# Input prefetch order, its arrival semaphores and a staging slot, with the place of the second weight transpose and one vector setup block

A Trainium2 kernel in raw Bass, reviewed for correctness before it was run.

## The reference

~~~python
import numpy as np
import jax
import jax.numpy as jnp
def _softmax(x, axis=-1):
    return jax.nn.softmax(x, axis=axis)
def _gelu(x):
    return jax.nn.gelu(x, approximate=True)
def _silu(x):
    return jax.nn.silu(x)
def _sigmoid(x):
    return jax.nn.sigmoid(x)
def _layernorm(x, axis=-1, eps=1e-05):
    m = jnp.mean(x, axis=axis, keepdims=True)
    v = jnp.var(x, axis=axis, keepdims=True)
    return (x - m) / jnp.sqrt(v + eps)
def _scatter_add(tgt, idx, src, axis=0):
    return tgt.at[idx].add(src)
def _segment_sum(src, seg, n):
    return jax.ops.segment_sum(src, seg, n)
kernel_name = 'mk_conv_seq_d2_conv_nchw16_r2_356d16'
def setup_inputs(seed: int=0):
    np.random.seed(seed)
    _w = jnp.asarray
    def _rec_inputs():
        import jax
        import jax.numpy as jnp
        _gk = jax.random.key(seed)
        x = -7.109e-05 + 0.9999 * jax.random.normal(jax.random.fold_in(_gk, 1), (1, 16, 1024, 1024), jnp.float32)
        return x
    x = _rec_inputs()
    def _L0_conv_setup():
        import jax, jax.numpy as jnp
        import numpy as np
        EPS = 1e-06
        key = jax.random.key(seed)
        k0, k1, k2 = jax.random.split(key, 3)
        B, H, S, MW = (1, 16, 1024, 32)
        x = jax.random.normal(k0, (B, H, S, S), dtype=jnp.float32)
        W1 = jax.random.normal(k1, (1, MW), dtype=jnp.float32)
        b1 = jnp.zeros((MW,), dtype=jnp.float32)
        W2 = jax.random.normal(k2, (MW, H), dtype=jnp.float32) * (1.0 / np.sqrt(MW))
        b2 = jnp.zeros((H,), dtype=jnp.float32)
        c = jnp.float32(0.1)
        L_multiplier = jnp.float32(1.0)
        init_L = jnp.float32(512.0)
        return {'x': x, 'W1': W1, 'b1': b1, 'W2': W2, 'b2': b2, 'c': c, 'L_multiplier': L_multiplier, 'init_L': init_L}
    _L0_conv_all = _L0_conv_setup()
    _L0_conv_in = {k: v for k, v in _L0_conv_all.items() if k in ('W1', 'b1', 'W2', 'b2', 'c', 'L_multiplier', 'init_L')}
    del _L0_conv_all
    def _L1_conv_setup():
        import jax, jax.numpy as jnp
        import numpy as np
        B, N, T, S = (1, 16, 1024, 1024)
        G, I = (1, 2)
        M = N // G
        key = jax.random.key(seed)
        ks = jax.random.split(key, 8)
        return {'inputs': jax.random.normal(ks[0], (B, N, T, S), dtype=jnp.float32), 'qw1': jax.random.normal(ks[1], (B, T, G, I, M), dtype=jnp.float32) * 0.05, 'qw2': jax.random.normal(ks[2], (B, T, G, I, M), dtype=jnp.float32) * 0.05, 'kw1': jax.random.normal(ks[3], (B, S, G, I, M), dtype=jnp.float32) * 0.05, 'kw2': jax.random.normal(ks[4], (B, S, G, I, M), dtype=jnp.float32) * 0.05, 'qdd': jax.random.normal(ks[5], (B, T, G, M), dtype=jnp.float32) * 0.05, 'kdd': jax.random.normal(ks[6], (B, S, G, M), dtype=jnp.float32) * 0.05, 'w': jax.random.normal(ks[7], (G, M, M), dtype=jnp.float32) * 0.02}
    _L1_conv_all = _L1_conv_setup()
    _L1_conv_in = {k: v for k, v in _L1_conv_all.items() if k in ('qw1', 'qw2', 'kw1', 'kw2', 'qdd', 'kdd', 'w')}
    del _L1_conv_all
    return {'x': x, 'L0_conv_W1': _L0_conv_in['W1'], 'L0_conv_b1': _L0_conv_in['b1'], 'L0_conv_W2': _L0_conv_in['W2'], 'L0_conv_b2': _L0_conv_in['b2'], 'L0_conv_c': _L0_conv_in['c'], 'L0_conv_L_multiplier': _L0_conv_in['L_multiplier'], 'L0_conv_init_L': _L0_conv_in['init_L'], 'L1_conv_qw1': _L1_conv_in['qw1'], 'L1_conv_qw2': _L1_conv_in['qw2'], 'L1_conv_kw1': _L1_conv_in['kw1'], 'L1_conv_kw2': _L1_conv_in['kw2'], 'L1_conv_qdd': _L1_conv_in['qdd'], 'L1_conv_kdd': _L1_conv_in['kdd'], 'L1_conv_w': _L1_conv_in['w']}
def reference(x, L0_conv_W1, L0_conv_b1, L0_conv_W2, L0_conv_b2, L0_conv_c, L0_conv_L_multiplier, L0_conv_init_L, L1_conv_qw1, L1_conv_qw2, L1_conv_kw1, L1_conv_kw2, L1_conv_qdd, L1_conv_kdd, L1_conv_w):
    import jax
    import jax.numpy as jnp
    def _L0_conv_ref(x, W1, b1, W2, b2, c, L_multiplier, init_L):
        import jax, jax.numpy as jnp
        import numpy as np
        EPS = 1e-06
        S = x.shape[-1]
        idx = jnp.arange(S)
        rel = jnp.tril(idx[:, None] - idx[None, :]).astype(jnp.float32)
        threshold = jnp.abs(L_multiplier * init_L)
        pos = jnp.maximum(rel.max(axis=-1), threshold)[:, None]
        nd = jnp.log(jnp.abs(c * rel) + 1.0) / (jnp.log(jnp.abs(c * pos) + 1.0) + EPS)
        nd = nd.astype(x.dtype)
        h = jax.nn.relu(nd[..., None] * W1[0] + b1)
        bias = jnp.einsum('qkm,mh->qkh', h, W2) + b2
        return x + bias.transpose(2, 0, 1)[None]
    def _L1_conv_ref(inputs, qw1, qw2, kw1, kw2, qdd, kdd, w):
        import jax, jax.numpy as jnp
        import numpy as np
        B, N, T, S = (1, 16, 1024, 1024)
        G, I = (1, 2)
        M = N // G
        b, n, t, s = inputs.shape
        g, m = (w.shape[0], w.shape[1])
        x = inputs.reshape(b, g, m, t, s)
        wi = w + jnp.eye(m, dtype=w.dtype)
        ret = jnp.einsum('BGMTS,GMN->BGNTS', x, wi)
        hq = jnp.einsum('BGMTS,BTGIM->BGITS', x, qw1)
        ret = ret + jnp.einsum('BGITS,BTGIM->BGMTS', hq, qw2)
        hk = jnp.einsum('BGMTS,BSGIM->BGITS', x, kw1)
        ret = ret + jnp.einsum('BGITS,BSGIM->BGMTS', hk, kw2)
        ret = ret + jnp.einsum('BGMTS,BTGM->BGMTS', x, qdd)
        ret = ret + jnp.einsum('BGMTS,BSGM->BGMTS', x, kdd)
        return ret.reshape(b, n, t, s)
    def _gn(v, G=8, eps=1e-05):
        B_, C_, H_, W_ = v.shape
        g = v.reshape(B_, G, C_ // G, H_, W_)
        m = jnp.mean(g, axis=(2, 3, 4), keepdims=True)
        s = jnp.var(g, axis=(2, 3, 4), keepdims=True)
        return ((g - m) / jnp.sqrt(s + eps)).reshape(v.shape)
    def _ln_c(v, eps=1e-06):
        m = jnp.mean(v, axis=1, keepdims=True)
        s = jnp.var(v, axis=1, keepdims=True)
        return (v - m) / jnp.sqrt(s + eps)
    def _ln_t(v, eps=1e-05):
        m = jnp.mean(v, axis=-1, keepdims=True)
        s = jnp.var(v, axis=-1, keepdims=True)
        return (v - m) / jnp.sqrt(s + eps)
    def _to_tokens(v):
        B_, C_, H_, W_ = v.shape
        return v.reshape(B_, C_, H_ * W_).transpose(0, 2, 1)
    def _from_tokens(t, like):
        B_, C_, H_, W_ = like.shape
        return t.transpose(0, 2, 1).reshape(B_, C_, H_, W_)
    x = _L0_conv_ref(x, L0_conv_W1, L0_conv_b1, L0_conv_W2, L0_conv_b2, L0_conv_c, L0_conv_L_multiplier, L0_conv_init_L)
    x = _L1_conv_ref(x, L1_conv_qw1, L1_conv_qw2, L1_conv_kw1, L1_conv_kw2, L1_conv_qdd, L1_conv_kdd, L1_conv_w)
    return x
_drawn_inputs = setup_inputs
def setup_inputs(seed=0):
    import zlib
    import numpy as np
    out = dict(_drawn_inputs(seed))
    spreads = {'L0_conv_b1': (0.0, 0.1), 'L0_conv_b2': (0.0, 0.1)}
    factors = {'L1_conv_qw1': 4.033, 'L1_conv_qw2': 4.011, 'L1_conv_kw1': 3.98, 'L1_conv_kw2': 3.996}
    for name, (base, spread) in spreads.items():
        noise = np.random.default_rng([zlib.crc32(name.encode()), seed]).standard_normal(out[name].shape)
        drawn = base * np.exp(spread * noise) if base else spread * noise
        out[name] = jnp.asarray(drawn.astype(out[name].dtype))
    for name, factor in factors.items():
        out[name] = (out[name] * factor).astype(out[name].dtype)
    return out
~~~

## The kernel before

This version passed the check below.

~~~python
import concourse.bass as bass
from concourse import mybir
F32 = mybir.dt.float32
ALU = mybir.AluOpType
ACT = mybir.ActivationFunctionType
P = 128
H = 16
S = 1024
W = 128
BLOCKS = S // W
GS = 2
GROUPS = BLOCKS // GS
GP = H * GS
HID = 32
SLOTS = P // HID
ROWS = 8
COLS = ROWS * W
COL_TILES = W // ROWS
BANK = 512
REGION_TILES = (8,) + (15,) * 8
REGIONS = len(REGION_TILES)
FIRST_TILE = [sum(REGION_TILES[:k]) for k in range(REGIONS)]
ALL_TILES = S // ROWS
HALF_TILES = ALL_TILES // 2
HOME_TILES = max(REGION_TILES)
HOMES = 3
STORE_PIECES = {8: (2, 3, 3), 15: (2, 3, 3, 3, 4)}
LAST_STORES = (2, 3, 3, 3, 2, 1, 1)
LOAD_PIECES = {8: (1, 3, 4), 15: (1, 3, 3, 3, 4, 1)}
PORTIONS = (3, 3, 2)
SHARED_PORTIONS = (2, 2)
CHUNK = 32
CHUNK_TILES = CHUNK // ROWS
CHUNKS = S // CHUNK
A_RING = 2
UNIT = 16
UNIT_TILES = UNIT // ROWS
UNITS = S // UNIT
A_UNIT = H * GS * UNIT
RING = 3
SETUP_TILES = 4
TURN_AT = 4
PART = S // 2
TABLE = S + W - 1
DMA = 16
BLOCK_ORDER = (0, 4, 1, 5, 2, 6, 3, 7)
PER_PIECE = BLOCKS * DMA
EPS = 1e-6
SMALL_SCRATCH = 256
def build(nc, x, W1, b1, W2, b2, c, L_mult, init_L, qw1, qw2, kw1, kw2, qdd, kdd, w, out):
    a_mats = nc.dram_tensor("a_mats", (CHUNKS, H, H, CHUNK), F32, kind="Internal").ap()
    b_mats = nc.dram_tensor("b_mats", (BLOCKS, H, H, W), F32, kind="Internal").ap()
    late_scales = nc.dram_tensor("late_scales", (P, PART), F32, kind="Internal").ap()
    from contextlib import ExitStack
    with ExitStack() as ctx:
        def sb(name, shape):
            return ctx.enter_context(nc.sbuf_tensor(name, shape, F32))
        def sem(name):
            return ctx.enter_context(nc.semaphore(name))
        homes = sb("homes", [P, HOMES * HOME_TILES * COLS])
        mats_b = sb("mats_b", [P, GS * H * W])
        mats_in = sb("mats_in", [P, A_RING * H * CHUNK])
        mats_a = sb("mats_a", [P, 2 * A_UNIT])
        own_block = sb("own_block", [P, GS])
        hidden = sb("hidden", [P, RING, COLS])
        log_table = sb("log_table", [P, TABLE])
        row_scale = sb("row_scale", [P, PART])
        w2_blocks = sb("w2_blocks", [P, 2, P // 2])
        w1_col = sb("w1_col", [P, 1])
        b1_col = sb("b1_col", [P, 1])
        b2_col = sb("b2_col", [P, 2])
        relu_b1 = sb("relu_b1", [P, 1])
        zero_col = sb("zero_col", [P, 1])
        slot_col = sb("slot_col", [P, 1])
        c_col = sb("c_col", [P, 1])
        thr_col = sb("thr_col", [P, 3])
        spare_0 = homes[:, (REGION_TILES[0] + 1) * COLS:HOME_TILES * COLS]
        spare_2 = homes[:, (2 * HOME_TILES + REGION_TILES[0]) * COLS:HOMES * HOME_TILES * COLS]
        comp = {"a": spare_2[:, 0:2048], "b": spare_2[:, 2048:4096]}
        term = {"a": spare_0[:, 0:2048], "b": spare_2[:, 4096:6144]}
        turned = term
        first = {"a": spare_2[:, 6144:6400], "b": spare_2[:, 6400:6656]}
        second = {"a": spare_2[:, 6656:6912], "b": spare_2[:, 6912:7168]}
        diag = {"a": spare_0[:, 2048:2176], "b": spare_0[:, 2176:2304]}
        w_eye = spare_0[:, 2304:2560]
        ident = spare_0[:, 2560:2688]
        w2_rows = spare_0[:, 2688:2704]
        scale_late = spare_0[:, 2816:2816 + PART]
        main = ctx.enter_context(nc.psum_tensor("main", [P, 2, COLS], F32))
        bias = ctx.enter_context(nc.psum_tensor("bias", [P, 2, COLS], F32))
        weights_in = {"a": sem("weights_in_a"), "b": sem("weights_in_b")}
        consts_in = sem("consts_in")
        w2_in = sem("w2_in")
        w1_in = sem("w1_in")
        b2_in = sem("b2_in")
        zeroed = sem("zeroed")
        mats_zeroed = sem("mats_zeroed")
        own_made = sem("own_made")
        indices_made = sem("indices_made")
        ident_made = sem("ident_made")
        dve_step = sem("dve_step")
        w2_placed = sem("w2_placed")
        logs_wanted = sem("logs_wanted")
        logs_made = sem("logs_made")
        tables_made = sem("tables_made")
        comp_made = sem("comp_made")
        scales_out = sem("scales_out")
        scales_in = sem("scales_in")
        mats_out = {"a": sem("mats_out_a"), "b": sem("mats_out_b")}
        relu_b1_made = sem("relu_b1_made")
        table_loaded = sem("table_loaded")
        const_bias_made = sem("const_bias_made")
        const_bias_read = sem("const_bias_read")
        x_in = [sem(f"x_in{i}") for i in range(6)]
        a_in = [sem(f"a_in{i}") for i in range(A_RING)]
        unit_ready = sem("unit_ready")
        b_in = sem("b_in")
        nd_ready = sem("nd_ready")
        hidden_ready = sem("hidden_ready")
        hidden_used = sem("hidden_used")
        y_ready = sem("y_ready")
        y_const_ready = sem("y_const_ready")
        main_ready = sem("main_ready")
        main_taken = [sem(f"main_taken{i}") for i in range(2)]
        out_done = [sem(f"out_done{i}") for i in range(len(LAST_STORES))]
        def tile_of(k, T):
            return FIRST_TILE[k] + T
        def groups_of(u):
            return 1 if u < HALF_TILES else 2
        def hidden_index(u, g):
            return u + max(0, u - HALF_TILES) + g
        def hidden_tile(u, g):
            return hidden[:, hidden_index(u, g) % RING, :]
        def turned_tile(part, half):
            return half if part == "b" else 2 + TURN_AT + half
        def b_tile(k, C):
            if k == 0:
                return 2 + C + (2 if C >= TURN_AT else 0)
            return SETUP_TILES + FIRST_TILE[k] + COL_TILES * k + C
        def a_tile(k, T):
            return SETUP_TILES + FIRST_TILE[k] + COL_TILES * (k + 1) + T
        def a_tile_of(u):
            k = max(r for r in range(REGIONS) if FIRST_TILE[r] <= u)
            return a_tile(k, u - FIRST_TILE[k])
        def emptied(i):
            return main_taken[i % 2], i // 2 + 1
        def bias_step(k, T):
            return 1 + T * (COL_TILES + REGION_TILES[k] - 3) // (REGION_TILES[k + 1] - 1)
        def bias_tile_at(k, s):
            if k + 1 < REGIONS:
                for T in range(REGION_TILES[k + 1]):
                    if bias_step(k, T) == s:
                        return T
            return None
        def place_of_row(u):
            k = max(r for r in range(REGIONS) if FIRST_TILE[r] <= u)
            return k, COL_TILES + u - FIRST_TILE[k]
        def place_of_bias(u):
            k = max(r for r in range(REGIONS) if FIRST_TILE[r] <= u)
            return (k - 1, bias_step(k - 1, u - FIRST_TILE[k])) if k else (-1, u)
        def place_of_unit(w):
            return place_of_row((w - 1) * UNIT_TILES - 1) if w >= 2 else (0, COL_TILES - 4)
        def chunk_behind(u):
            if u == 0:
                return A_RING
            v, odd = divmod(u + 2 * CHUNK_TILES + 1, CHUNK_TILES)
            return v if odd == 0 and A_RING < v < CHUNKS else None
        def steps(k):
            return range(COL_TILES + REGION_TILES[k])
        def piece_start(sizes, i):
            return sum(sizes[:i])
        def times(pieces, i, k):
            return sum(i < len(pieces(r)) for r in range(k + 1))
        def store_pieces(k):
            return LAST_STORES if k == REGIONS - 1 else STORE_PIECES[REGION_TILES[k]]
        def load_pieces(k):
            return LOAD_PIECES[REGION_TILES[k]]
        def piece_of(sizes, T):
            return min(i for i in range(len(sizes)) if T < sum(sizes[:i + 1]))
        def x_landed(k, T):
            i = piece_of(load_pieces(k), T)
            return x_in[i], times(load_pieces, i, k) * PER_PIECE
        low_half, high_half, whole = slice(0, P // 2), slice(P // 2, P), slice(0, P)
        def y_slot(k, T):
            return k % HOMES * HOME_TILES + T
        def x_slot(k, T):
            return (y_slot(k, T) + 1) % (HOMES * HOME_TILES)
        def mixed_slot(k, T):
            return (k + 2) % HOMES * HOME_TILES + T
        def y_rows(into, k, T, b):
            at = homes[into, y_slot(k, T) * COLS:y_slot(k, T) * COLS + COLS]
            return at.rearrange("p (j s b) -> p b j s", s=W, b=2)[:, b]
        def x_rows(of, k, T, b):
            at = homes[of, x_slot(k, T) * COLS:x_slot(k, T) * COLS + COLS]
            return at.rearrange("p (j b s) -> p b j s", s=W, b=2)[:, b]
        def mixed_columns(k, C):
            at = homes[:, mixed_slot(k, 0) * COLS:mixed_slot(k, REGION_TILES[k]) * COLS]
            return at.rearrange("p (t s) -> p t s", s=W)[:, :, C * ROWS:(C + 1) * ROWS]
        def column_sums(k, C):
            half = main[:, b_tile(k, C) % 2, :].rearrange("p (s t) -> p t s", s=ROWS)
            return half[:, 0:REGION_TILES[k] * ROWS, :]
        def of_block(tensor, pitch, b, offset, dims):
            start = (b // GS) * GP + b % GS
            return bass.AP(tensor, start * pitch + offset, [[GS * pitch, H]] + dims)
        def home_rows(b, slot, n):
            return of_block(homes, HOMES * HOME_TILES * COLS, b, slot * COLS, [[W, n], [1, W]])
        def store_block(eng, k, i, b):
            T, n = piece_start(store_pieces(k), i), store_pieces(k)[i] * ROWS
            t0 = tile_of(k, T) * ROWS
            return eng.dma_start(out[0, :, t0:t0 + n, b * W:(b + 1) * W], home_rows(b, mixed_slot(k, T), n))
        def is_shared(k, i):
            return k == REGIONS - 1 or i == len(store_pieces(k)) - 1
        def portions_of(k, i):
            return SHARED_PORTIONS if is_shared(k, i) else PORTIONS
        def portion_blocks(k, i, p):
            sizes = portions_of(k, i)
            return BLOCK_ORDER[sum(sizes[:p]):sum(sizes[:p + 1])]
        def portions_at(k, s):
            found = []
            for r, step in ((k - 1, s + REGION_TILES[k - 1] if k else -1), (k, s - COL_TILES)):
                if r < 0:
                    continue
                for i in range(len(store_pieces(r))):
                    p = step - piece_start(store_pieces(r), i + 1)
                    if 0 <= p < len(portions_of(r, i)):
                        found.append((r, i, p))
            return found
        def rank_one(eng, part, i, dst):
            shape = [P, BLOCKS, H, H]
            u = first[part].rearrange("p (b i m) -> p b i m", b=BLOCKS, i=2)[:, :, i, :]
            v = second[part].rearrange("p (b i m) -> p b i m", b=BLOCKS, i=2)[:, :, i, :]
            return eng.tensor_tensor(dst.rearrange("p (b m n) -> p b m n", b=BLOCKS, m=H),
                                     u.unsqueeze(3).to_broadcast(shape), v.unsqueeze(2).to_broadcast(shape), ALU.mult)
        def diagonal(ap, blocks):
            return bass.AP(ap.tensor, ap.offset, [list(ap.ap[0]), [H * H, blocks], [H + 1, H]])
        block = ctx.enter_context(nc.Block())
        @block.sync
        def _(sp):
            def load_compact(part, v1, v2, vd):
                for dst, src in ((first[part], v1), (second[part], v2)):
                    sp.dma_start(dst.rearrange("p (b i) -> p b i", b=BLOCKS),
                                 src.rearrange("o (b p) g i m -> p (o b) (g i m)", p=P)).then_inc(weights_in[part], DMA)
                sp.dma_start(diag[part].rearrange("p (b m) -> p b m", b=BLOCKS),
                             vd.rearrange("o (b p) g m -> p (o b) (g m)", p=P)).then_inc(weights_in[part], DMA)
            def load_x(k, i):
                T, n = piece_start(load_pieces(k), i), load_pieces(k)[i]
                if k >= 1 and T + 1 >= HOME_TILES:
                    sp.wait_ge(out_done[0], times(store_pieces, 0, k - 1) * PER_PIECE)
                elif k >= 2 and T + 1 < REGION_TILES[k - 2]:
                    left = piece_of(store_pieces(k - 2), min(T + n, REGION_TILES[k - 2] - 1))
                    sp.wait_ge(out_done[left], times(store_pieces, left, k - 2) * PER_PIECE)
                t0 = tile_of(k, T) * ROWS
                for b in BLOCK_ORDER:
                    sp.dma_start(home_rows(b, x_slot(k, T), n * ROWS),
                                 x[0, :, t0:t0 + n * ROWS, b * W:(b + 1) * W]).then_inc(x_in[i], DMA)
            def load_mats_a(v):
                if v >= A_RING:
                    sp.wait_ge(unit_ready, (v - A_RING + 1) * (CHUNK // UNIT))
                for g in range(GROUPS):
                    src = bass.AP(a_mats.tensor, v * H * H * CHUNK, [[H * CHUNK, H], [0, GS], [1, H * CHUNK]])
                    sp.dma_start(mats_in[GP * g:GP * (g + 1), v % A_RING * H * CHUNK:(v % A_RING + 1) * H * CHUNK], src)\
                        .then_inc(a_in[v % A_RING], DMA)
            def store_upper(k, i):
                taken, count = emptied(a_tile(k, piece_start(store_pieces(k), i + 1) - 1))
                sp.wait_ge(taken, count)
                for b in BLOCK_ORDER[sum(SHARED_PORTIONS):]:
                    store_block(sp, k, i, b).then_inc(out_done[i], DMA)
            def load_mats_b():
                for b in range(BLOCKS):
                    sp.dma_start(of_block(mats_b, GS * H * W, b, b % GS * W, [[GS * W, H], [1, W]]),
                                 b_mats[b]).then_inc(b_in, DMA)
            def save_mats(part):
                for half in range(2):
                    taken, count = emptied(turned_tile(part, half))
                    sp.wait_ge(taken, count)
                    src = turned[part][:, half * COLS:(half + 1) * COLS]
                    m = slice(half * (H // 2), (half + 1) * (H // 2))
                    if part == "b":
                        dst = b_mats[:, m].rearrange("b m n j -> (m n) b j")
                        src = src.rearrange("p (b j) -> p b j", b=BLOCKS)
                    else:
                        dst = a_mats[:, m].rearrange("v m n e -> (m n) v e")
                        src = src.rearrange("p (v e) -> p v e", e=CHUNK)
                    sp.dma_start(dst, src).then_inc(mats_out[part], DMA)
            load_compact("b", kw1, kw2, kdd)
            load_x(0, 0)
            load_compact("a", qw1, qw2, qdd)
            sp.dma_start(w_eye, w.rearrange("g m n -> g (m n)").partition_broadcast(P)).then_inc(weights_in["a"], DMA)
            load_x(0, 1)
            load_x(0, 2)
            save_mats("b")
            sp.wait_ge(mats_out["b"], 2 * DMA)
            sp.wait_ge(mats_zeroed, 1)
            load_mats_b()
            for i in range(3):
                load_x(1, i)
            save_mats("a")
            load_x(1, 3)
            sp.wait_ge(mats_out["a"], 2 * DMA)
            for v in range(A_RING):
                load_mats_a(v)
            load_x(1, 4)
            sp.wait_ge(tables_made, 3)
            sp.dma_start(late_scales, scale_late).then_inc(scales_out, DMA)
            loaded = [3, 5] + [0] * (REGIONS - 2)
            for k in range(REGIONS):
                while k + 1 < REGIONS and loaded[k + 1] < 5:
                    load_x(k + 1, loaded[k + 1])
                    loaded[k + 1] += 1
                if k == 2:
                    sp.wait_ge(scales_out, DMA)
                    sp.wait_ge(nd_ready, PART // 2 // ROWS)
                    sp.dma_start(row_scale[:, 0:PART // 2], late_scales[:, 0:PART // 2]).then_inc(scales_in, DMA)
                if k == 4:
                    sp.wait_ge(nd_ready, PART // ROWS)
                    sp.dma_start(row_scale[:, PART // 2:], late_scales[:, PART // 2:]).then_inc(scales_in, DMA)
                for T in range(REGION_TILES[k]):
                    v = chunk_behind(tile_of(k, T))
                    if v is not None:
                        load_mats_a(v)
                    if k + 1 < REGIONS and T == min(6, REGION_TILES[k] - 4):
                        load_x(k + 1, 5)
                    if k + 1 < REGIONS and T == REGION_TILES[k] - 2:
                        store_upper(k, len(store_pieces(k)) - 1)
                    if k == REGIONS - 1:
                        for i in range(len(store_pieces(k))):
                            if T == piece_start(store_pieces(k), i + 1) - 1:
                                store_upper(k, i)
                    if k + 2 < REGIONS and T in (7, 10, 13):
                        load_x(k + 2, loaded[k + 2])
                        loaded[k + 2] += 1
            for i in range(len(out_done)):
                sp.wait_ge(out_done[i], times(store_pieces, i, REGIONS - 1) * PER_PIECE)
        @block.gpsimd
        def _(pool):
            nc.gpsimd.iota(log_table[:], pattern=[[1, TABLE]], base=-(W - 1), channel_multiplier=0,
                           allow_small_or_imprecise_dtypes=True).then_inc(indices_made, 1)
            pool.wait_ge(indices_made, 1)
            for q in range(SLOTS):
                nc.gpsimd.iota(slot_col[HID * q:HID * (q + 1), :], pattern=[[1, 1]], base=W * q,
                               channel_multiplier=0, allow_small_or_imprecise_dtypes=True).then_inc(indices_made, 1)
            pool.wait_ge(indices_made, SLOTS + 1)
            nc.gpsimd.memset(ident, 0.0).then_inc(ident_made, 1)
            pool.wait_ge(ident_made, 1)
            nc.gpsimd.affine_select(out=ident, in_=ident, compare_op=ALU.not_equal, fill=1.0, base=0,
                                    pattern=[[-1, P]], channel_multiplier=1).then_inc(ident_made, 1)
            pool.wait_ge(ident_made, 2)
            pool.wait_ge(tables_made, 1)
            pool.wait_ge(logs_made, 2)
            pool.wait_ge(own_made, 1)
            tile_of_hidden = [u for u in range(ALL_TILES) for g in range(groups_of(u))]
            spread = 0
            def spread_unit(w):
                v, half = divmod(w, CHUNK // UNIT)
                pool.wait_ge(a_in[v % A_RING], (v // A_RING + 1) * GROUPS * DMA)
                if w >= 2:
                    pool.wait_ge(main_ready, a_tile_of((w - 1) * UNIT_TILES - 1) + 1)
                rows = mats_in[:, v % A_RING * H * CHUNK:(v % A_RING + 1) * H * CHUNK]\
                    .rearrange("p (n e) -> p n e", n=H)[:, :, half * UNIT:(half + 1) * UNIT]
                nc.gpsimd.tensor_tensor(
                    mats_a[:, w % 2 * A_UNIT:(w % 2 + 1) * A_UNIT].rearrange("p (n b e) -> p n b e", n=H, b=GS),
                    rows.unsqueeze(2).to_broadcast([P, H, GS, UNIT]),
                    bass.AP(own_block, 0, [[GS, P], [0, H], [1, GS], [0, UNIT]]), ALU.mult).then_inc(unit_ready, 1)
            for u in range(ALL_TILES):
                t0 = u * ROWS
                if t0 == W:
                    pool.wait_ge(tables_made, 2)
                if t0 == PART:
                    pool.wait_ge(scales_in, DMA)
                if t0 == PART + PART // 2:
                    pool.wait_ge(scales_in, 2 * DMA)
                for g in range(groups_of(u)):
                    h = hidden_index(u, g)
                    while h >= RING and spread < UNITS and place_of_unit(spread) <= place_of_bias(tile_of_hidden[h - RING]):
                        spread_unit(spread)
                        spread += 1
                    if h >= RING:
                        pool.wait_ge(hidden_used, h - RING + 1)
                    logs = log_table[:, t0 - SLOTS * W * g:t0 - SLOTS * W * g + ROWS]
                    scales = row_scale[:, t0 % PART:t0 % PART + ROWS]
                    nc.gpsimd.tensor_tensor(
                        hidden_tile(u, g).rearrange("p (j s) -> p j s", j=ROWS),
                        bass.AP(logs.tensor, logs.offset, [list(logs.ap[0]), [1, ROWS], [1, W]]),
                        bass.AP(scales.tensor, scales.offset, [list(scales.ap[0]), [1, ROWS], [0, W]]),
                        ALU.mult).then_inc(nd_ready, 1)
            while spread < UNITS:
                spread_unit(spread)
                spread += 1
        @block.scalar
        def _(act):
            act.dma_start(c_col[:], c.partition_broadcast(P)).then_inc(consts_in, DMA)
            act.dma_start(thr_col[:, 0:1], L_mult.partition_broadcast(P)).then_inc(consts_in, DMA)
            act.dma_start(thr_col[:, 1:2], init_L.partition_broadcast(P)).then_inc(consts_in, DMA)
            for col, vector in ((w1_col, W1), (b1_col, b1)):
                act.dma_start(col[:, 0:1], bass.AP(vector.tensor, vector.offset, [[0, SLOTS], [1, HID], [1, 1]]))\
                    .then_inc(w1_in, DMA)
            act.dma_start(w2_rows[:], bass.AP(W2.tensor, W2.offset, [[0, SLOTS], [H, HID], [1, H]])).then_inc(w2_in, DMA)
            for g in range(GROUPS):
                act.dma_start(b2_col[GP * g:GP * (g + 1), 0:1],
                              bass.AP(b2.tensor, b2.offset, [[1, H], [0, GS], [1, 1]])).then_inc(b2_in, DMA)
            act.wait_ge(zeroed, 1)
            nc.scalar.activation(relu_b1[:], zero_col[:], ACT.Ln, bias=1.0).then_inc(table_loaded, 1)
            act.wait_ge(logs_wanted, 1)
            nc.scalar.activation(row_scale[:, 0:W], row_scale[:, 0:W], ACT.Ln, bias=1.0, scale=c_col[:, 0:1])\
                .then_inc(logs_made, 1)
            act.wait_ge(logs_wanted, 2)
            nc.scalar.activation(log_table[:], log_table[:], ACT.Ln, bias=1.0, scale=c_col[:, 0:1]).then_inc(logs_made, 1)
            for part in (row_scale[:, W:], scale_late):
                nc.scalar.activation(part, part, ACT.Ln, bias=1.0, scale=c_col[:, 0:1]).then_inc(logs_made, 1)
            act.wait_ge(w1_in, 2 * DMA)
            act.wait_ge(table_loaded, 1)
            nc.scalar.activation(relu_b1[:], b1_col[:], ACT.Relu).then_inc(relu_b1_made, 1)
            nc.scalar.activation(mats_b[:], zero_col[:].to_broadcast([P, GS * H * W]), ACT.Copy)\
                .then_inc(mats_zeroed, 1)
            def make_hidden(u):
                for g in range(groups_of(u)):
                    act.wait_ge(nd_ready, hidden_index(u, g) + 1)
                    nc.scalar.activation(hidden_tile(u, g), hidden_tile(u, g), ACT.Relu, bias=b1_col[:, 0:1])\
                        .then_inc(hidden_ready, 1)
            def add_const_bias(k, T):
                if groups_of(tile_of(k, T)) == 2:
                    return
                landed, count = x_landed(k, T)
                act.wait_ge(landed, count)
                if tile_of(k, T):
                    act.wait_ge(y_const_ready, tile_of(k, T))
                for b in range(2):
                    add = nc.scalar.activation(y_rows(high_half, k, T, b), x_rows(high_half, k, T, b),
                                               ACT.Identity, bias=b2_col[high_half, 1:2])
                add.then_inc(y_const_ready, 1)
            def take_turned(part):
                for half in range(2):
                    i = turned_tile(part, half)
                    act.wait_ge(main_ready, i + 1)
                    nc.scalar.activation(turned[part][:, half * COLS:(half + 1) * COLS], main[:, i % 2, :], ACT.Copy)\
                        .then_inc(main_taken[i % 2], 1)
            def take_b(k, C):
                if k == 1 and C == 0:
                    act.wait_ge(mats_out["a"], 2 * DMA)
                    act.wait_ge(scales_out, DMA)
                act.wait_ge(main_ready, b_tile(k, C) + 1)
                nc.scalar.activation(mixed_columns(k, C), column_sums(k, C), ACT.Copy)\
                    .then_inc(main_taken[b_tile(k, C) % 2], 1)
            for T in range(REGION_TILES[0]):
                make_hidden(tile_of(0, T))
                if T == 0:
                    act.wait_ge(const_bias_read, 1)
                add_const_bias(0, T)
                if T == 2:
                    take_turned("b")
            for k in range(REGIONS):
                if k + 1 < REGIONS:
                    make_hidden(tile_of(k + 1, 0))
                for s in steps(k):
                    for r, i, p in portions_at(k, s):
                        if p == 0:
                            taken, count = emptied(a_tile(r, piece_start(store_pieces(r), i + 1) - 1))
                            act.wait_ge(taken, count)
                        for b in portion_blocks(r, i, p):
                            store_block(act, r, i, b).then_inc(out_done[i], DMA)
                    if s == TURN_AT and k == 0:
                        take_turned("a")
                    if s < COL_TILES and (k == 0 or s % 2 == 0):
                        take_b(k, s)
                    T = bias_tile_at(k, s)
                    if T is not None:
                        if T + 1 < REGION_TILES[k + 1]:
                            make_hidden(tile_of(k + 1, T + 1))
                        add_const_bias(k + 1, T)
            r = REGIONS - 1
            for i in range(len(store_pieces(r))):
                for p in range(len(portions_of(r, i))):
                    if piece_start(store_pieces(REGIONS - 1), i + 1) + p >= REGION_TILES[REGIONS - 1]:
                        if p == 0:
                            taken, count = emptied(a_tile(REGIONS - 1, piece_start(store_pieces(REGIONS - 1), i + 1) - 1))
                            act.wait_ge(taken, count)
                        for b in portion_blocks(r, i, p):
                            store_block(act, REGIONS - 1, i, b).then_inc(out_done[i], DMA)
        @block.vector
        def _(dve):
            counted = [0]
            def step(instruction):
                counted[0] += 1
                instruction.then_inc(dve_step, 1)
                dve.wait_ge(dve_step, counted[0])
            def absolute(ap):
                return dve.scalar_tensor_tensor(out=ap, in0=ap, scalar=-1.0, in1=ap, op0=ALU.mult, op1=ALU.max)
            dve.memset(zero_col[:], 0.0).then_inc(zeroed, 1)
            dve.memset(w2_blocks[:], 0.0).then_inc(zeroed, 1)
            dve.wait_ge(consts_in, 3 * DMA)
            step(absolute(c_col[:]))
            step(dve.tensor_tensor(thr_col[:, 2:3], thr_col[:, 0:1], thr_col[:, 1:2], ALU.mult))
            step(absolute(thr_col[:, 2:3]))
            dve.wait_ge(indices_made, SLOTS + 1)
            dve.tensor_scalar(row_scale[:, 0:W], log_table[:, W - 1:2 * W - 1], thr_col[:, 2:3], None, ALU.max)\
               .then_inc(logs_wanted, 1)
            step(dve.tensor_scalar(row_scale[:, W:], log_table[:, 2 * W - 1:W - 1 + PART], thr_col[:, 2:3], None, ALU.max))
            step(dve.tensor_scalar(scale_late, log_table[:, W - 1 + PART:], thr_col[:, 2:3], None, ALU.max))
            dve.tensor_scalar(log_table[:], log_table[:], slot_col[:, 0:1], 0.0, ALU.subtract, ALU.max)\
               .then_inc(logs_wanted, 1)
            def compact(part):
                dve.wait_ge(weights_in[part], DMA * (3 + (part == "a")))
                if part == "a":
                    eye = diagonal(w_eye, 1)
                    step(dve.tensor_scalar(eye, eye, 1.0, None, ALU.add))
                rank_one(dve, part, 0, comp[part])
                step(rank_one(dve, part, 1, term[part]))
                step(dve.tensor_tensor(comp[part], comp[part], term[part], ALU.add))
                if part == "a":
                    blocks = comp[part].rearrange("p (b f) -> p b f", b=BLOCKS)
                    step(dve.tensor_tensor(blocks, blocks, w_eye.unsqueeze(1).to_broadcast([P, BLOCKS, H * H]), ALU.add))
                on = diagonal(comp[part], BLOCKS)
                dve.tensor_tensor(on, on, diag[part].rearrange("p (b m) -> p b m", b=BLOCKS), ALU.add)\
                   .then_inc(comp_made, 1)
            def invert(scales):
                step(dve.tensor_scalar(scales, scales, EPS, None, ALU.add))
                step(dve.reciprocal(scales, scales))
                dve.tensor_scalar(scales, scales, w1_col[:, 0:1], None, ALU.mult).then_inc(tables_made, 1)
            dve.wait_ge(logs_made, 1)
            dve.wait_ge(w1_in, 2 * DMA)
            invert(row_scale[:, 0:W])
            dve.wait_ge(ident_made, 2)
            dve.tensor_reduce(own_block[:], ident.rearrange("p (q b) -> p b q", b=GS), mybir.AxisListType.X, ALU.add)\
               .then_inc(own_made, 1)
            dve.wait_ge(w2_in, DMA)
            dve.wait_ge(zeroed, 2)
            for q in range(SLOTS):
                at = q // GS * GP + q % GS
                rows_q = w2_rows[HID * q:HID * (q + 1), :]
                dve.tensor_copy(bass.AP(w2_blocks, HID * q * P + at, [[P, HID], [P // 2, 2], [GS, H]]),
                                rows_q.unsqueeze(1).to_broadcast([HID, 2, H])).then_inc(w2_placed, 1)
            compact("b")
            dve.wait_ge(b2_in, GROUPS * DMA)
            step(dve.tensor_copy(b2_col[:, 1:2], b2_col[:, 0:1]))
            dve.wait_ge(const_bias_made, 1)
            dve.tensor_tensor(b2_col[P // 2:, 1:2], b2_col[P // 2:, 0:1], bias[P // 2:, 1, 0:1], ALU.add)\
               .then_inc(const_bias_read, 1)
            dve.wait_ge(const_bias_read, 1)
            def take_b(k, C):
                if k == 1 and C == 1:
                    dve.wait_ge(mats_out["a"], 2 * DMA)
                    dve.wait_ge(scales_out, DMA)
                dve.wait_ge(main_ready, b_tile(k, C) + 1)
                dve.tensor_copy(mixed_columns(k, C), column_sums(k, C)).then_inc(main_taken[b_tile(k, C) % 2], 1)
            def finish_tile(k, T):
                if T == 0:
                    for C in range(COL_TILES - 2, COL_TILES):
                        taken, count = emptied(b_tile(k, C))
                        dve.wait_ge(taken, count)
                i = a_tile(k, T)
                dve.wait_ge(main_ready, i + 1)
                at = homes[:, mixed_slot(k, T) * COLS:mixed_slot(k, T + 1) * COLS]
                dve.tensor_tensor(at, main[:, i % 2, :], at, ALU.add).then_inc(main_taken[i % 2], 1)
            def falling(u, b, first_partition, partitions):
                return bass.AP(bias, first_partition * 2 * COLS + u % 2 * COLS + b * BANK + W - 1,
                               [[2 * COLS, partitions], [W, ROWS // 2], [-1, W]])
            def add_bias(k, T):
                u = tile_of(k, T)
                landed, count = x_landed(k, T)
                dve.wait_ge(landed, count)
                if u:
                    dve.wait_ge(y_ready, u)
                if u == HALF_TILES:
                    dve.wait_ge(y_const_ready, HALF_TILES)
                dve.wait_ge(hidden_used, hidden_index(u, groups_of(u) - 1) + 1)
                both = groups_of(u) == 2
                rows = whole if both else low_half
                for b in range(2):
                    add = dve.scalar_tensor_tensor(
                        out=y_rows(rows, k, T, b), in0=falling(u, b, 0 if both else b * (P // 2), P if both else P // 2),
                        scalar=b2_col[rows, 0:1], in1=x_rows(rows, k, T, b), op0=ALU.add, op1=ALU.add)
                add.then_inc(y_ready, 1)
            for T in range(REGION_TILES[0]):
                add_bias(0, T)
            compact("a")
            dve.wait_ge(logs_made, 4)
            for k in range(REGIONS):
                for s in steps(k):
                    if s >= COL_TILES:
                        finish_tile(k, s - COL_TILES)
                    elif k and not (s % 2 == 0):
                        take_b(k, s)
                    T = bias_tile_at(k, s)
                    if T is not None:
                        add_bias(k + 1, T)
                    if k == 0 and T == 1:
                        invert(row_scale[:, W:])
                    if k == 0 and T == 3:
                        invert(scale_late)
        @block.tensor
        def _(pe):
            def transposes(part):
                pe.wait_ge(comp_made, 1 + (part == "a"))
                for half in range(2):
                    i = turned_tile(part, half)
                    if i >= 2:
                        taken, count = emptied(i - 2)
                        pe.wait_ge(taken, count)
                    for b in range(BLOCKS):
                        at = (2 * b + half) * P
                        mm = pe.transpose(main[:, i % 2, b * P:(b + 1) * P], comp[part][:, at:at + P], ident)
                    mm.then_inc(main_ready, 1)
            pe.wait_ge(ident_made, 2)
            pe.wait_ge(w2_placed, SLOTS)
            pe.wait_ge(relu_b1_made, 1)
            pe.matmul(bias[high_half, 1, 0:1], w2_blocks[:, 1, :], relu_b1[:, 0:1], start=True, stop=True)\
              .then_inc(const_bias_made, 1)
            pe.wait_ge(const_bias_read, 1)
            def of_group(g):
                return slice(GP * g, GP * (g + 1))
            def staggered(j, g):
                return (j + (ROWS // 2) * (g % 2)) % ROWS
            def a_weights(g, w, row):
                pitch = 2 * A_UNIT
                return bass.AP(mats_a, GP * g * pitch + w % 2 * A_UNIT + row, [[pitch, GP], [UNIT, GP]])
            def b_weights(g, col):
                return bass.AP(mats_b, GP * g * GP * W + col, [[GP * W, GP], [W, GP]])
            def y_row(k, T, g, j):
                at = y_slot(k, T) * COLS + j // 2 * 2 * W
                return homes[of_group(g), at:at + 2 * W].rearrange("p (s b) -> p s b", b=2)[:, :, j % 2]
            def y_column(k, g, col):
                rows = homes[of_group(g), y_slot(k, 0) * COLS:y_slot(k, REGION_TILES[k]) * COLS]
                return rows.rearrange("p (j s b) -> p j s b", s=W, b=2)[:, :, col, :]
            def a_rows(k, T):
                i = a_tile(k, T)
                w, part = divmod(tile_of(k, T), UNIT_TILES)
                pe.wait_ge(unit_ready, w + 1)
                taken, count = emptied(i - 2)
                pe.wait_ge(taken, count)
                for n in range(ROWS):
                    for g in range(GROUPS):
                        j = staggered(n, g)
                        mm = pe.matmul(main[of_group(g), i % 2, j * W:(j + 1) * W], a_weights(g, w, part * ROWS + j),
                                       y_row(k, T, g, j), start=True, stop=True)
                mm.then_inc(main_ready, 1)
            def b_columns(k, C):
                i = b_tile(k, C)
                taken, count = emptied(i - 2)
                pe.wait_ge(taken, count)
                for n in range(ROWS):
                    for g in range(GROUPS):
                        j = staggered(n, g)
                        mm = pe.matmul(main[of_group(g), i % 2, j * W:j * W + REGION_TILES[k] * ROWS],
                                       b_weights(g, C * ROWS + j), y_column(k, g, C * ROWS + j), start=True, stop=True)
                mm.then_inc(main_ready, 1)
            def bias_tile(u):
                if u >= 2:
                    pe.wait_ge(y_ready, u - 1)
                groups = groups_of(u)
                pe.wait_ge(hidden_ready, hidden_index(u, groups - 1) + 1)
                for b in range(2):
                    for g in range(groups):
                        into = low_half if (g if groups == 2 else b) == 0 else high_half
                        rows = hidden_tile(u, g).rearrange("p (j b s) -> p b j s", s=W, b=2)[:, b]
                        mm = pe.matmul(bias[into, u % 2, b * BANK:(b + 1) * BANK], w2_blocks[:, g, :], rows,
                                       start=True, stop=True)
                        if b == 1:
                            mm.then_inc(hidden_used, 1)
            for T in range(REGION_TILES[0]):
                if T == 2:
                    transposes("b")
                bias_tile(tile_of(0, T))
            for k in range(REGIONS):
                pe.wait_ge(y_ready, tile_of(k, REGION_TILES[k]))
                if FIRST_TILE[k] < HALF_TILES:
                    pe.wait_ge(y_const_ready, min(HALF_TILES, tile_of(k, REGION_TILES[k])))
                if k == 0:
                    pe.wait_ge(b_in, PER_PIECE)
                for s in steps(k):
                    if k == 0 and s == TURN_AT:
                        transposes("a")
                    if s < COL_TILES:
                        b_columns(k, s)
                    else:
                        a_rows(k, s - COL_TILES)
                    T = bias_tile_at(k, s)
                    if T is not None:
                        bias_tile(tile_of(k + 1, T))
_INS = ["x", "L0_conv_W1", "L0_conv_b1", "L0_conv_W2", "L0_conv_b2", "L0_conv_c", "L0_conv_L_multiplier",
        "L0_conv_init_L", "L1_conv_qw1", "L1_conv_qw2", "L1_conv_kw1", "L1_conv_kw2", "L1_conv_qdd", "L1_conv_kdd",
        "L1_conv_w"]
def kernel(**inputs):
    import numpy as np
    import concourse.bacc as bacc
    from concourse.bass_utils import run_bass_kernel_spmd
    nc = bacc.Bacc("TRN2", target_bir_lowering=False, num_devices=1, dynamic_dma_scratch_size=SMALL_SCRATCH)
    arrays, args = {}, []
    for name in _INS:
        a = np.ascontiguousarray(inputs[name])
        if a.ndim < 2 and a.size == 1:
            a = a.reshape(1, 1)
        arrays[f"in_{name}"] = a
        args.append(nc.dram_tensor(f"in_{name}", a.shape, mybir.dt.from_np(a.dtype), kind="ExternalInput").ap())
    result = nc.dram_tensor("out_mixed", (1, H, S, S), F32, kind="ExternalOutput").ap()
    build(nc, *args, result)
    r = run_bass_kernel_spmd(nc, [arrays], core_ids=[0])
    return r.results[0]["out_mixed"]
~~~

## The change

The change starts input loads earlier. The last tile of region 1 is staged in an unused slot of home 0, so its load need not wait for a region 0 store, and two large pieces of region 2 are loaded as soon as the setup scratch in home 2 is dead. Arrival semaphores are split by region parity so that loads of neighbouring regions can be in flight together. The transposes of the row matrices move from column step 4 to step 6, and the vector engine finishes the constant bias before it builds the column matrices, so the tensor engine and ScalarE start sooner.

~~~diff
--- before.py
+++ after.py
@@ -38,9 +38,9 @@
 UNITS = S // UNIT
 A_UNIT = H * GS * UNIT
 RING = 3
 SETUP_TILES = 4
-TURN_AT = 4
+TURN_AT = 6
 PART = S // 2
 TABLE = S + W - 1
 DMA = 16
 BLOCK_ORDER = (0, 4, 1, 5, 2, 6, 3, 7)
@@ -110,9 +110,9 @@
         relu_b1_made = sem("relu_b1_made")
         table_loaded = sem("table_loaded")
         const_bias_made = sem("const_bias_made")
         const_bias_read = sem("const_bias_read")
-        x_in = [sem(f"x_in{i}") for i in range(6)]
+        x_in = [[sem(f"x_in{parity}_{i}") for i in range(6)] for parity in range(2)]
         a_in = [sem(f"a_in{i}") for i in range(A_RING)]
         unit_ready = sem("unit_ready")
         b_in = sem("b_in")
         nd_ready = sem("nd_ready")
@@ -178,13 +178,15 @@
         def piece_of(sizes, T):
             return min(i for i in range(len(sizes)) if T < sum(sizes[:i + 1]))
         def x_landed(k, T):
             i = piece_of(load_pieces(k), T)
-            return x_in[i], times(load_pieces, i, k) * PER_PIECE
+            return x_in[k % 2][i], sum(i < len(load_pieces(r)) for r in range(k % 2, k + 1, 2)) * PER_PIECE
         low_half, high_half, whole = slice(0, P // 2), slice(P // 2, P), slice(0, P)
         def y_slot(k, T):
             return k % HOMES * HOME_TILES + T
         def x_slot(k, T):
+            if k == 1 and T == REGION_TILES[1] - 1:
+                return HOME_TILES - 1
             return (y_slot(k, T) + 1) % (HOMES * HOME_TILES)
         def mixed_slot(k, T):
             return (k + 2) % HOMES * HOME_TILES + T
         def y_rows(into, k, T, b):
@@ -243,17 +245,17 @@
                 sp.dma_start(diag[part].rearrange("p (b m) -> p b m", b=BLOCKS),
                              vd.rearrange("o (b p) g m -> p (o b) (g m)", p=P)).then_inc(weights_in[part], DMA)
             def load_x(k, i):
                 T, n = piece_start(load_pieces(k), i), load_pieces(k)[i]
-                if k >= 1 and T + 1 >= HOME_TILES:
+                if k >= 2 and T + 1 >= HOME_TILES:
                     sp.wait_ge(out_done[0], times(store_pieces, 0, k - 1) * PER_PIECE)
                 elif k >= 2 and T + 1 < REGION_TILES[k - 2]:
                     left = piece_of(store_pieces(k - 2), min(T + n, REGION_TILES[k - 2] - 1))
                     sp.wait_ge(out_done[left], times(store_pieces, left, k - 2) * PER_PIECE)
                 t0 = tile_of(k, T) * ROWS
                 for b in BLOCK_ORDER:
                     sp.dma_start(home_rows(b, x_slot(k, T), n * ROWS),
-                                 x[0, :, t0:t0 + n * ROWS, b * W:(b + 1) * W]).then_inc(x_in[i], DMA)
+                                 x[0, :, t0:t0 + n * ROWS, b * W:(b + 1) * W]).then_inc(x_in[k % 2][i], DMA)
             def load_mats_a(v):
                 if v >= A_RING:
                     sp.wait_ge(unit_ready, (v - A_RING + 1) * (CHUNK // UNIT))
                 for g in range(GROUPS):
@@ -287,27 +289,30 @@
             load_compact("a", qw1, qw2, qdd)
             sp.dma_start(w_eye, w.rearrange("g m n -> g (m n)").partition_broadcast(P)).then_inc(weights_in["a"], DMA)
             load_x(0, 1)
             load_x(0, 2)
+            load_x(1, 0)
             save_mats("b")
+            load_x(1, 1)
             sp.wait_ge(mats_out["b"], 2 * DMA)
             sp.wait_ge(mats_zeroed, 1)
             load_mats_b()
-            for i in range(3):
-                load_x(1, i)
+            load_x(1, 2)
             save_mats("a")
             load_x(1, 3)
             sp.wait_ge(mats_out["a"], 2 * DMA)
             for v in range(A_RING):
                 load_mats_a(v)
             load_x(1, 4)
             sp.wait_ge(tables_made, 3)
             sp.dma_start(late_scales, scale_late).then_inc(scales_out, DMA)
-            loaded = [3, 5] + [0] * (REGIONS - 2)
+            load_x(1, 5)
+            load_x(2, 3)
+            load_x(2, 4)
+            order = {k: [0, 1, 2, 3, 4] if k > 2 else [0, 1, 2] for k in range(2, REGIONS)}
             for k in range(REGIONS):
-                while k + 1 < REGIONS and loaded[k + 1] < 5:
-                    load_x(k + 1, loaded[k + 1])
-                    loaded[k + 1] += 1
+                while 2 <= k + 1 < REGIONS and order[k + 1]:
+                    load_x(k + 1, order[k + 1].pop(0))
                 if k == 2:
                     sp.wait_ge(scales_out, DMA)
                     sp.wait_ge(nd_ready, PART // 2 // ROWS)
                     sp.dma_start(row_scale[:, 0:PART // 2], late_scales[:, 0:PART // 2]).then_inc(scales_in, DMA)
@@ -317,19 +322,18 @@
                 for T in range(REGION_TILES[k]):
                     v = chunk_behind(tile_of(k, T))
                     if v is not None:
                         load_mats_a(v)
-                    if k + 1 < REGIONS and T == min(6, REGION_TILES[k] - 4):
+                    if 1 <= k < REGIONS - 1 and T == 6:
                         load_x(k + 1, 5)
                     if k + 1 < REGIONS and T == REGION_TILES[k] - 2:
                         store_upper(k, len(store_pieces(k)) - 1)
                     if k == REGIONS - 1:
                         for i in range(len(store_pieces(k))):
                             if T == piece_start(store_pieces(k), i + 1) - 1:
                                 store_upper(k, i)
                     if k + 2 < REGIONS and T in (7, 10, 13):
-                        load_x(k + 2, loaded[k + 2])
-                        loaded[k + 2] += 1
+                        load_x(k + 2, order[k + 2].pop(0))
             for i in range(len(out_done)):
                 sp.wait_ge(out_done[i], times(store_pieces, i, REGIONS - 1) * PER_PIECE)
         @block.gpsimd
         def _(pool):
@@ -528,14 +532,14 @@
                 at = q // GS * GP + q % GS
                 rows_q = w2_rows[HID * q:HID * (q + 1), :]
                 dve.tensor_copy(bass.AP(w2_blocks, HID * q * P + at, [[P, HID], [P // 2, 2], [GS, H]]),
                                 rows_q.unsqueeze(1).to_broadcast([HID, 2, H])).then_inc(w2_placed, 1)
-            compact("b")
             dve.wait_ge(b2_in, GROUPS * DMA)
             step(dve.tensor_copy(b2_col[:, 1:2], b2_col[:, 0:1]))
             dve.wait_ge(const_bias_made, 1)
             dve.tensor_tensor(b2_col[P // 2:, 1:2], b2_col[P // 2:, 0:1], bias[P // 2:, 1, 0:1], ALU.add)\
                .then_inc(const_bias_read, 1)
+            compact("b")
             dve.wait_ge(const_bias_read, 1)
             def take_b(k, C):
                 if k == 1 and C == 1:
                     dve.wait_ge(mats_out["a"], 2 * DMA)
~~~

## The check

The check is the build for the chip, then a run in the instruction-level simulator with its race detector on. The run must end, and the outputs must be finite and agree with the reference within bounds. The ways it can end:

A. it passes
B. a data race: two accesses to the same memory (SBUF, PSUM or DRAM) that nothing orders, a PSUM bank conflict among them
C. a semaphore race: a wait that different increments can meet, or an increment or clear that is not ordered with a wait and can change what the wait sees
D. deadlock or hang: instructions wait on each other for ever, whether the build finds the cycle, the simulator stops, or the run times out
E. NaN or inf turns up in an output or on the way
F. wrong values: finite, but they differ from the reference by more than the check allows
G. a read of memory that was never written or still holds another tile's data, or an access out of bounds
H. the build refuses the kernel: no space, an operand or instruction that the hardware rules do not allow, or a check of the builder such as low-precision accumulation
I. the chip stops the program with an error

## The review, before the run

**Early load of region 2, pieces 3 and 4 (highest risk).** `load_x(2, 3)` fills slots 38–40 and `load_x(2, 4)` fills 41–44. Neither waits inside `load_x`, since T+1 is 8 and 11 and `REGION_TILES[0]` is 8. Those slots are exactly `spare_2`: both `comp`, `term["b"]`/`turned["b"]`, `first` and `second`.
- SP has already passed `sp.wait_ge(mats_out["a"], 2 * DMA)`. Behind it lie `main_taken` of both turned tiles, ScalarE's wait on `main_ready`, the PE transposes and `comp_made` 2. So `comp["a"]`, `first` and `second` are finished.
- `comp["b"]` and `turned["b"]` are closed by the earlier wait on `mats_out["b"]`.
- Region 0's mixed output uses slots 30–37 only, so nothing overlaps.

**New staging slot.** `x_slot(1, 14)` is now 14, which is columns 5120–6143 of `spare_0`. Setup uses `spare_0` only up to 2816+512 = 3328, and region 0 uses slots 0–8. The load therefore needs no wait.
- The slot is next written as mixed tile (1, 14) by `take_b(1, C)`.
- PE starts region 1 only after `y_ready` ≥ 23 and `y_const_ready` ≥ 23, so both readers of the slot (DVE low half, ScalarE high half) are done before `main_ready` lets a writer through.
- Piece 5 is one tile, so the jump never splits a DMA. Piece 4 stays in slots 26–29.

**The removed `out_done[0]` wait.** It also kept region 1's stores from filling region 0's count.
- SP now waits for 128 in `load_x(2, 0)`, at k=0, T=7.
- ScalarE waits for that load in `add_const_bias(2, 0)` at step 1 of region 1. Its first store of region 1 piece 0 comes at step 18.
- Pieces 1 and 2 are ordered the same way through `load_x(2, 1)` and `load_x(2, 2)`.
- y of region 2 in slot 30 still waits for x(2, 0), which follows the store of mixed (0, 0).

**Arrival counts.**
- Region 1 waits for 128 on `x_in[1][i]` and region 3 for 256.
- Region 2 waits for 256 on pieces 0–2 and for 128 on pieces 3–5, because region 0 has three pieces. This matches the issued loads.
- A load of k+2 waits for a store of region k, or for `out_done[0]` of region k+1 for piece 5. The exceptions are pieces 3 and 4 of region 2, which are the first increments on their semaphores. No wait can be met by a later region.

**Coverage of the loads.**
- Region 1: pieces 0–5, once each, in the prologue.
- Region 2: 3 and 4 early, 0 at k=0 T=7, 1 and 2 at the start of k=1, 5 at k=1 T=6.
- Region 3 on: 0–2 at T=7, 10, 13 two regions before, 3 and 4 at the next start, 5 at T=6. No `pop` meets an empty list, and k=7 loads piece 5 of region 8.

**Transpose position.**
- Turned tiles become 8 and 9, column tiles 0–5 become 2–7, and 6–15 become 10–19. `a_tile(0, 0)` stays 20, so the numbering has no gap.
- PE and ScalarE both act at s=6 before column 6. Tile 8 waits for tile 6, and tile 10 waits for tile 8.

**Deadlock.**
- Before s=6, ScalarE needs x(1, 0..3), which are pieces 0 and 1. Both are issued before SP blocks on the "a" matrices.
- Piece 2 (s=7) is issued before `save_mats("a")`. Piece 3 is needed at s=11, piece 4 at s=16, piece 5 at s=22.
- `tables_made` 3 comes from DVE after T=3 at s=5, which needs only pieces 0 and 1.
- Pool first needs `a_in` before hidden tile 19, well past s=6.

**Moved `compact("b")`.** The constant bias needs `w2_placed`, `relu_b1_made` and `b2_in`, none of which depends on it. PE asks for `comp_made` 1 only at T=2. `step` counts follow program order, and `b2_col` is untouched until the later `const_bias_read` wait.

**Other.** Six semaphores are added, about 56 in all against the 256 on the core that the Trainium skill's overview page gives, of which some are reserved. SBUF and PSUM allocation and the arithmetic are unchanged.

**Least trusted place:** the unguarded loads of region 2 over `spare_2`, which rest on a long transitive chain.

A 88%, B 5%, C 2%, D 2%, E 0.5%, F 1%, G 1%, H 0.3%, I 0.2%.

Forecast: A.

## The result

The version passed the check. It also gave the right result on a Trainium2 chip.

## An earlier try

An earlier version of this change failed with a semaphore race:

~~~text
SemaphoreRace: SP (I-83) increments semaphore 125:x_in0 from 128 to 144 and is not ordered after Activation (I-1393)'s wait for it >= 128, which can be met by SP (I-55) (incremented it to 16), SP (I-56) (incremented it to 32), SP (I-57) (incremented it to 48), SP (I-58) (incremented it to 64), SP (I-59) (incremented it to 80), SP (I-60) (incremented it to 96), SP (I-61) (incremented it to 112), SP (I-62) (incremented it to 128) and also by SP (I-56) (incremented it to 32), SP (I-57) (incremented it to 48), SP (I-58) (incremented it to 64), SP (I-59) (incremented it to 80), SP (I-60) (incremented it to 96), SP (I-61) (incremented it to 112), SP (I-62) (incremented it to 128) and this update: on hardware the wait may pass after either.
~~~

From that version to this one:

~~~diff
--- before.py
+++ after.py
@@ -111,7 +111,7 @@
         table_loaded = sem("table_loaded")
         const_bias_made = sem("const_bias_made")
         const_bias_read = sem("const_bias_read")
-        x_in = [sem(f"x_in{i}") for i in range(6)]
+        x_in = [[sem(f"x_in{parity}_{i}") for i in range(6)] for parity in range(2)]
         a_in = [sem(f"a_in{i}") for i in range(A_RING)]
         unit_ready = sem("unit_ready")
         b_in = sem("b_in")
@@ -179,7 +179,7 @@
             return min(i for i in range(len(sizes)) if T < sum(sizes[:i + 1]))
         def x_landed(k, T):
             i = piece_of(load_pieces(k), T)
-            return x_in[i], times(load_pieces, i, k) * PER_PIECE
+            return x_in[k % 2][i], sum(i < len(load_pieces(r)) for r in range(k % 2, k + 1, 2)) * PER_PIECE
         low_half, high_half, whole = slice(0, P // 2), slice(P // 2, P), slice(0, P)
         def y_slot(k, T):
             return k % HOMES * HOME_TILES + T
@@ -254,7 +254,7 @@
                 t0 = tile_of(k, T) * ROWS
                 for b in BLOCK_ORDER:
                     sp.dma_start(home_rows(b, x_slot(k, T), n * ROWS),
-                                 x[0, :, t0:t0 + n * ROWS, b * W:(b + 1) * W]).then_inc(x_in[i], DMA)
+                                 x[0, :, t0:t0 + n * ROWS, b * W:(b + 1) * W]).then_inc(x_in[k % 2][i], DMA)
             def load_mats_a(v):
                 if v >= A_RING:
                     sp.wait_ge(unit_ready, (v - A_RING + 1) * (CHUNK // UNIT))
~~~

## Why

**Arrival semaphores.** The earlier try decides this one. Its printed difference from the passing version is only the split of `x_in` and the counts that follow from it.

- The reported increment, SP I-83, is the first transfer of `load_x(1, 0)`. Counting from the report, I-55 to I-62 are the eight of `load_x(0, 0)`. Three transfers of `load_compact("a", ...)` follow, then one for `w_eye`, then eight each for `load_x(0, 1)` and `load_x(0, 2)`, which ends at I-82.
- The wait for 128 on `x_in0` is ScalarE's in `add_const_bias(0, 0)`, because region 0's first piece is one tile.
- SP has no wait between I-55 and I-83. The count can therefore reach 128 with 16 from region 1 and one block of region 0 still missing. ScalarE reads blocks 4 to 7 there, so if the missing block is one of those it would read data that has not landed; DVE's `add_bias(0, 0)` waits for the same count and reads blocks 0 to 3.
- The Trainium skill's page "DMA: Bandwidth & Descriptors" warns of this: two transfers in flight on one semaphore can fill each other's count.
- In the kernel before, `load_x(1, 0)` came after `save_mats("b")`. That waits for `take_turned("b")`, which ScalarE runs at T == 2, after its wait at T = 0.

Now region 1 counts on `x_in[1]`. The next user of `x_in[0][0]` is `load_x(2, 0)`, and it first waits for `out_done[0]` ≥ 128, which region 0's inputs must precede. The count must skip regions too: keeping `times(load_pieces, i, k)` would ask pieces 0 to 2 of region 1 for 256 on semaphores holding 128, and region 1 would stall (not run).

**Region 2 loads over `spare_2`.** `load_x(2, 3)` and `load_x(2, 4)` fill slots 38 to 44, the whole of `spare_2`, and wait for nothing inside `load_x`. SP has already passed `sp.wait_ge(mats_out["a"], 2 * DMA)`. Behind that wait stand `main_taken`, the PE transposes and `comp_made` at 2, and the earlier wait on `mats_out["b"]` covers `turned["b"]`, so the scratch is dead. Issued before `save_mats("a")`, they could overwrite `comp["a"]` while PE still reads it (not run). On `x_in[0][3]` and `x_in[0][4]` they are the first increments, because region 0 has three pieces.

**Slot 14.** `return HOME_TILES - 1` places x(1, 14) at columns 5120 to 6143 of `spare_0`, and setup uses columns below 3328. The next writers are `take_b(1, C)`. They wait for `main_ready`, which PE gives for region 1 only after `y_ready` and `y_const_ready` reach 23. Without the new slot, dropping the `out_done[0]` wait would let x(1, 14) land in slot 30 over mixed tile (0, 0) (not run).

**Place of the transposes.** PE, ScalarE and `b_tile` all read `TURN_AT`. Turned tiles are 8 and 9, columns take 2 to 7 and 10 to 19, and row tiles start at 20.

**Load order against the blocked queue.** ScalarE takes the turned tiles at step 6. Before that it handles x(1, 0) to x(1, 3), at steps 1, 2, 4 and 5. These are pieces 0 and 1, both issued before `save_mats("a")` blocks SP. Were piece 1 issued after it, ScalarE would wait at step 2 for x(1, 1), while SP waited for tile 8, which ScalarE takes later in its own order (not run).

**Moved `compact("b")`.** The constant bias needs `w2_placed`, `relu_b1_made` and `b2_in`, none of them made by `compact("b")`.

**Not settled.** The runs isolate only the semaphore split. The other orderings rest on reading the code and on the clean pass. No timing is shown, so nothing says whether the change is faster.

## On a chip

This version also gave the right result on a Trainium2 chip. One right run shows one interleaving: by the Trainium skill's page "DMA: Bandwidth & Descriptors", transfers finish independently over up to 16 engines, so a count met by the wrong transfer might not show in a given run. No chip run of the earlier try is shown, and no speed.

## The review in hindsight

The forecast was right. The deciding step was "Arrival counts": it set the counts of regions 1 to 3, 128 or 256, against the loads issued, and tied each later load on a semaphore to a store of an older region. It also saw that region 2's pieces 3 and 4 are the first increments on theirs.

One real gap is that the review never says why the split is needed. `load_x(1, 0)` now stands before `save_mats("b")` with no wait between it and `load_x(0, 0)`. On a shared `x_in[0]`, region 1's increments could meet region 0's wait, and the earlier try failed exactly there. The intent only says that neighbouring regions can be in flight together. The review named the unguarded loads over `spare_2` as least trusted. That chain was worth working through and it held, but the one failure shown came from the shared arrival semaphore.

## What to carry to other kernels

When a load is moved ahead of a wait, list every semaphore it increments and ask whether an earlier transfer on the same semaphore may still be in flight. If so, a wait for less than the full count of both can be met in part by the wrong transfer, so give the two separate semaphores and recompute each count over only the transfers that now feed it. Then find, for each reuse of a semaphore, the wait that shows the older count was complete.
